# A change to a kernel

A Trainium2 kernel in Tile for eight cores. Each change is traced through the code before it is run; then its result is given, and at the end why.

## The inputs

From the reference program:

~~~python
kernel_name = 'mk_seq_postln_d2_jaxref_r4_633cd6'
~~~

The reference program's inputs, by name, type and shape, before any split over the cores:

~~~text
L0_attn_x: bfloat16 [4, 1024, 256]
L0_attn_A: bfloat16 [16]
L0_attn_W_b: bfloat16 [16, 256]
L0_attn_b_b: bfloat16 [16]
L0_attn_W_c: bfloat16 [256, 16]
L0_attn_b_c: bfloat16 [256]
L0_attn_D: bfloat16 [256]
L0_attn_W_t: bfloat16 [1, 256]
L0_attn_b_t: bfloat16 [1]
L0_attn_W_o: bfloat16 [256, 256]
L0_attn_b_o: bfloat16 [256]
L0_ffn_Wg: bfloat16 [256, 8]
L0_ffn_W1: bfloat16 [8, 256, 512]
L0_ffn_b1: bfloat16 [8, 512]
L0_ffn_W2: bfloat16 [8, 512, 256]
L0_ffn_b2: bfloat16 [8, 256]
L1_attn_ln_w: bfloat16 [256]
L1_attn_ln_b: bfloat16 [256]
L1_attn_W_qkv: bfloat16 [256, 768]
L1_attn_b_qkv: bfloat16 [768]
L1_attn_W_proj: bfloat16 [256, 256]
L1_attn_b_proj: bfloat16 [256]
L1_ffn_w_gate: bfloat16 [704, 256]
L1_ffn_w_up: bfloat16 [704, 256]
L1_ffn_w_down: bfloat16 [256, 704]
~~~

## The kernel

This version passes the check below.

~~~python
from concourse import mybir
import concourse.bass as bass
dt = mybir.dt
BF, F32, I32, FR, H16 = dt.bfloat16, dt.float32, dt.int32, dt.float32r, dt.float16
AF = mybir.ActivationFunctionType
ALU = mybir.AluOpType
AX = mybir.AxisListType
G8 = [list(range(8))]
ALLAX = ("core_a", "core_b", "hbm")
def input_shard_spec():
    return {
        "L0_attn_x": (("core_a", "core_b"), None, None),
        "L1_ffn_w_gate": (ALLAX, None),
        "L1_ffn_w_up": (ALLAX, None),
        "L1_ffn_w_down": (ALLAX, None),
    }
def kernel(tc, ins, outs):
    nc = tc.nc
    V, S, GP, PE, SY = nc.vector, nc.scalar, nc.gpsimd, nc.tensor, nc.sync
    out = outs[0]
    from contextlib import ExitStack
    with ExitStack() as es:
        cst = es.enter_context(tc.tile_pool(name="cst", bufs=1))
        rvp = es.enter_context(tc.tile_pool(name="rvp", bufs=2))
        sm = es.enter_context(tc.tile_pool(name="sm", bufs=4))
        psS = es.enter_context(tc.tile_pool(name="psS", bufs=2, space=bass.MemoryType.PSUM))
        psG = es.enter_context(tc.tile_pool(name="psG", bufs=3, space=bass.MemoryType.PSUM))
        psO = es.enter_context(tc.tile_pool(name="psO", bufs=1, space=bass.MemoryType.PSUM))
        dr = es.enter_context(tc.tile_pool(name="dr", bufs=1, space=bass.MemoryType.DRAM))
        cnt = [0]
        def ct(shape, dtype=BF, name=None):
            cnt[0] += 1
            return cst.tile(shape, dtype, name=name or f"c{cnt[0]}")
        def gps(shape, dtype=F32):
            return psG.tile(shape, dtype, name="g", tag="g")
        es1 = ExitStack()
        s1 = es1.enter_context(tc.tile_pool(name="s1", bufs=1))
        def st1(shape, dtype=BF, name=None):
            return s1.tile(shape, dtype, name=name)
        pidv = V.partition_id()
        half_off = (pidv % 2) * 512
        partner = (pidv // 2) * 2 + 1 - (pidv % 2)
        ENG = mybir.EngineType
        early = ExitStack()
        early.enter_context(tc.manual_schedule(engines={ENG.PE, ENG.Activation, ENG.DVE, ENG.Pool}))
        xb = st1([128, 8, 256], name="xb")
        xin = ins["L0_attn_x"][0].rearrange("(j p) d -> p j d", p=128)
        SY.dma_start(out=xb[:, 0:4], in_=xin[:, 0:4])
        SY.dma_start(out=xb[:, 4:8], in_=xin[:, 4:8])
        identf = ct([128, 128], F32, name="identf")
        GP.memset(identf[:], 0.0)
        GP.affine_select(out=identf[:], in_=identf[:], compare_op=ALU.not_equal, fill=1.0, base=0,
                         pattern=[[-1, 128]], channel_multiplier=1)
        pexp = ct([128, 3], F32, name="pexp")
        V.memset(pexp[:, 0:2], -0.5)
        V.memset(pexp[:, 2:3], 0.5)
        wbt = st1([64, 256], name="wbt")
        V.memset(wbt[:], 0.0)
        wcb = st1([128, 2, 33], name="wcb")
        V.memset(wcb[:], 0.0)
        e32 = ct([1, 33], name="e32")
        V.memset(e32[:], 0.0)
        V.memset(e32[:, 32:33], 1.0)
        wz = ct([128, 512], name="wz")
        V.memset(wz[:], 0.5)
        ident = ct([128, 128], name="ident")
        V.tensor_copy(ident[:], identf[:])
        mask = ct([128, 2], F32, name="mask")
        V.tensor_reduce(out=mask[:], in_=identf[:].rearrange("p (g a j) -> p a g j", a=2, j=16), op=ALU.add, axis=AX.XY)
        warm = ct([128, 1], F32, name="warm")
        S.activation(warm[:], pexp[:, 0:1], AF.Exp)
        S.dma_start(out=wbt[0:16, :], in_=ins["L0_attn_W_b"][:, :])
        S.dma_start(out=wbt[32:48, :], in_=ins["L0_attn_W_t"][:, :].to_broadcast([16, 256]))
        wo = st1([128, 2, 256], name="wo")
        wg = ct([128, 2, 8], name="wg")
        Dt = ct([128, 2], name="Dt")
        At = ct([16, 1], name="At")
        btt = ct([16, 1], name="btt")
        bbr = ct([1, 16], name="bbr")
        bor = ct([1, 256], name="bor")
        lnw = ct([128, 2], name="lnw")
        lnb = ct([128, 2], name="lnb")
        with nc.allow_non_contiguous_dma(reason="small vectors"):
            SY.dma_start(out=bbr[:], in_=ins["L0_attn_b_b"][:].rearrange("(o p) -> o p", o=1))
            SY.dma_start(out=At[:], in_=ins["L0_attn_A"][:].rearrange("(p o) -> p o", o=1))
            SY.dma_start(out=btt[:], in_=ins["L0_attn_b_t"][:].rearrange("(p o) -> p o", o=1).to_broadcast([16, 1]))
            SY.dma_start(out=wo[:], in_=ins["L0_attn_W_o"][:, :].rearrange("(k p) d -> p k d", p=128))
            SY.dma_start(out=Dt[:], in_=ins["L0_attn_D"][:].rearrange("(k p) -> p k", p=128))
            SY.dma_start(out=bor[:], in_=ins["L0_attn_b_o"][:].rearrange("(o p) -> o p", o=1))
            SY.dma_start(out=wcb[:, :, 0:16], in_=ins["L0_attn_W_c"][:, :].rearrange("(k p) n -> p k n", p=128))
            SY.dma_start(out=wcb[:, :, 32:33], in_=ins["L0_attn_b_c"][:].rearrange("(k p o) -> p k o", p=128, o=1))
            SY.dma_start(out=wg[:], in_=ins["L0_ffn_Wg"][:, :].rearrange("(k p) e -> p k e", p=128))
            b1n = ct([32, 128], name="b1n")
            SY.dma_start(out=b1n[:], in_=ins["L0_ffn_b1"][:, :].rearrange("e (t p) -> (e t) p", p=128))
            w1 = cst.tile([128, 8, 2, 512], BF, name="w1", tag="w1")
            w2 = ct([128, 8, 4, 256], name="w2")
            for e in range(8):
                SY.dma_start(out=w1[:, e], in_=ins["L0_ffn_W1"][e].rearrange("(k p) h -> p k h", p=128))
                SY.dma_start(out=w2[:, e], in_=ins["L0_ffn_W2"][e].rearrange("(k p) d -> p k d", p=128))
                if e == 1:
                    b2t = ct([8, 256], name="b2t")
                    SY.dma_start(out=b2t[:], in_=ins["L0_ffn_b2"][:, :])
            SY.dma_start(out=lnw[:], in_=ins["L1_attn_ln_w"][:].rearrange("(k p) -> p k", p=128))
            SY.dma_start(out=lnb[:], in_=ins["L1_attn_ln_b"][:].rearrange("(k p) -> p k", p=128))
        wqkv = ct([128, 2, 768], name="wqkv")
        SY.dma_start(out=wqkv[:], in_=ins["L1_attn_W_qkv"][:, :].rearrange("(k p) c -> p k c", p=128))
        bqn = ct([6, 128], name="bqn")
        SY.dma_start(out=bqn[:], in_=ins["L1_attn_b_qkv"][:].rearrange("(t p) -> t p", p=128))
        wpn = ct([128, 2, 256], name="wpn")
        wpj = ins["L1_attn_W_proj"]
        SY.dma_start(out=wpn[:], in_=wpj[:, :].rearrange("(k p) c -> p k c", p=128))
        bpr = ct([1, 256], name="bpr")
        SY.dma_start(out=bpr[:], in_=ins["L1_attn_b_proj"][:].rearrange("(o p) -> o p", o=1))
        fw = ct([128, 3, 176], name="fw")
        for i, nm in enumerate(("gate", "up", "down")):
            src = ins["L1_ffn_w_" + nm][:, :].flatten().rearrange("(p f) -> p f", p=128)
            SY.dma_start(out=fw[:, i, :], in_=src)
        ones = ct([1, 512], name="ones")
        GP.memset(ones[:], 1.0)
        ha = st1([33, 512], FR, name="ha")
        GP.memset(ha[:].bitcast(F32), 0.0)
        GP.memset(ha[32:33, :].bitcast(F32), 1.0)
        def keep_warm(n, cols=512):
            for _ in range(n):
                d = gps([128, 512])
                PE.matmul(d[:, 0:cols], wz[:, 0:128], wz[:, 0:cols], start=True, stop=True)
        xT = st1([128, 2, 1024], name="xT")
        wbT = st1([128, 2, 64], name="wbT")
        woT = st1([128, 2, 256], name="woT")
        asc = ct([16, 2], F32, name="asc")
        bth = ct([16, 1], F32, name="bth")
        th = st1([16, 1024], F32, name="th")
        dec = st1([16, 1024], F32, name="dec")
        hs = st1([16, 1024], F32, name="hs")
        xts = []
        for hf in range(2):
            pt = psS.tile([128, 2, 512], BF, name="S", tag="S")
            for k in range(2):
                for j in range(4):
                    PE.transpose(pt[:, k, j * 128:(j + 1) * 128], xb[:, hf * 4 + j, k * 128:(k + 1) * 128], ident[:])
            if hf == 0:
                V.tensor_copy(xT[:, :, 0:512], pt[:])
                pw = gps([128, 2, 64], BF)
                for k in range(2):
                    PE.transpose(pw[:, k, :], wbt[:, k * 128:(k + 1) * 128], ident[0:64, 0:64])
                V.tensor_copy(wbT[:], pw[:])
                V.tensor_scalar(bth[:], btt[:], 0.5, None, ALU.mult)
                V.tensor_scalar(asc[:, 0:1], At[:], 0.495, None, ALU.mult)
                V.tensor_scalar(asc[:, 1:2], At[:], 0.505, None, ALU.mult)
            else:
                S.copy(xT[:, :, 512:1024], pt[:])
        pbs = []
        for hf in range(2):
            hsl = slice(hf * 512, (hf + 1) * 512)
            pb = gps([64, 512])
            PE.matmul(pb[:], wbT[:, 0, :], xT[:, 0, hsl], start=True, stop=False)
            PE.matmul(pb[0:16, :], bbr[:], ones[:], start=False, stop=False)
            PE.matmul(pb[:], wbT[:, 1, :], xT[:, 1, hsl], start=False, stop=True)
            S.activation(th[:, hsl], pb[32:48, :], AF.Tanh, bias=bth[:], scale=0.5)
            S.activation(dec[:, hsl], th[:, hsl], AF.Exp, bias=asc[:, 1:2], scale=asc[:, 0:1])
            pbs.append(pb)
            if hf == 0:
                pt = psS.tile([128, 2, 256], BF, name="S", tag="S")
                for k in range(2):
                    for m in range(2):
                        PE.transpose(pt[:, k, m * 128:(m + 1) * 128], wo[:, m, k * 128:(k + 1) * 128], ident[:])
        xTo = st1([128, 2, 512], FR, name="xTo")
        V.tensor_copy(xTo[:], xT[:, :, bass.ds(half_off, 512)])
        V.tensor_copy(woT[:], pt[:])
        Df = ct([128, 2], F32, name="Df")
        V.tensor_copy(Df[:], Dt[:])
        woD = st1([128, 2, 256], FR, name="woD")
        for k in range(2):
            V.tensor_scalar(woD[:, k], woT[:, k], Df[:, k:k + 1], None, ALU.mult)
        for k in range(2):
            GP.tensor_tensor(woD[:, k, k * 128:(k + 1) * 128], woD[:, k, k * 128:(k + 1) * 128], identf[:], ALU.add)
        V.tensor_tensor_scan(hs[:, 0:512], dec[:, 0:512], pbs[0][0:16, :], 0.0, ALU.mult, ALU.add)
        V.tensor_tensor_scan(hs[:, 512:1024], dec[:, 512:1024], pbs[1][0:16, :], hs[:, 511:512], ALU.mult, ALU.add)
        r2p = psO.tile([33, 256], F32, name="O", tag="O")
        for k in range(2):
            PE.matmul(r2p[:], wcb[:, k, :], woT[:, k, :], start=(k == 0), stop=False)
        PE.matmul(r2p[:], e32[:], bor[:], start=False, stop=True)
        R2 = st1([33, 256], FR, name="R2")
        S.copy(R2[:], r2p[:])
        V.tensor_copy(ha[0:16, :], hs[:, bass.ds(half_off, 512)])
        def ln_stats(src, nm, double=False):
            st = sm.tile([128, 6], F32, name="st", tag="st")
            V.bn_stats(st[:], src)
            mv = sm.tile([128, 2], F32, name="mv", tag="mv")
            V.bn_aggr(mv[:], st[:])
            if not double:
                ve = sm.tile([128, 1], F32, name="ve", tag="ve")
                V.tensor_scalar(ve[:], mv[:, 1:2], 1e-5, None, ALU.add)
                rs = sm.tile([128, 1], F32, name="rs", tag="rs")
                GP.tensor_tensor(rs[:], ve[:], pexp[:, 0:1], ALU.pow)
                return mv, rs
            ve = sm.tile([128, 3], F32, name="ve3", tag="ve3")
            V.tensor_scalar(ve[:, 0:1], mv[:, 1:2], 1e-5, None, ALU.add)
            V.tensor_scalar(ve[:, 1:3], mv[:, 1:2].to_broadcast([128, 2]), 1.0 + 1e-5, 1e-10, ALU.mult, ALU.add)
            rs = sm.tile([128, 3], F32, name="rs3", tag="rs3")
            GP.tensor_tensor(rs[:], ve[:], pexp[:], ALU.pow)
            return mv, rs
        acc = ct([128, 4, 256], F32, name="acc")
        x1T = ct([128, 2, 512], name="x1T")
        yps = []
        for hf in range(2):
            yp = psS.tile([128, 2, 256], F32, name="S", tag="S")
            for tt in range(2):
                tsl = slice((hf * 2 + tt) * 128, (hf * 2 + tt + 1) * 128)
                for k in range(2):
                    PE.matmul(yp[:, tt, :], xTo[:, k, tsl], woD[:, k, :], start=(tt == 0 and k == 0), stop=False)
            yps.append(yp)
        b1T = ct([128, 32], F32, name="b1T")
        pt = gps([128, 32], BF)
        PE.transpose(pt[:], b1n[:], ident[0:32, 0:32])
        S.copy(b1T[:], pt[:])
        keep_warm(2)
        lnv = []
        for hf in range(2):
            yp = yps[hf]
            for tt in range(2):
                tsl = slice((hf * 2 + tt) * 128, (hf * 2 + tt + 1) * 128)
                PE.matmul(yp[:, tt, :], ha[:, tsl], R2[:], start=False, stop=(tt == 1))
            mv = sm.tile([128, 2, 2], F32, name="mv2", tag="mv2")
            ve = sm.tile([128, 2], F32, name="ve2", tag="ve2")
            for tt in range(2):
                st = sm.tile([128, 6], F32, name="st", tag="st")
                V.bn_stats(st[:], yp[:, tt, :])
                V.bn_aggr(mv[:, tt, :], st[:])
            V.tensor_scalar(ve[:], mv[:, :, 1], 1e-5, None, ALU.add)
            rs = sm.tile([128, 2], F32, name="rs2", tag="rs2")
            GP.tensor_tensor(rs[:], ve[:], pexp[:, 0:2], ALU.pow)
            lnv.append((mv, rs))
        def ln1(hf):
            mv, rs = lnv[hf]
            pt = gps([128, 2, 2, 128])
            for tt in range(2):
                t = hf * 2 + tt
                V.tensor_scalar(acc[:, t, :], yps[hf][:, tt, :], mv[:, tt, 0:1], rs[:, tt:tt + 1], ALU.subtract, ALU.mult)
                for k in range(2):
                    PE.transpose(pt[:, k, tt, :], acc[:, t, k * 128:(k + 1) * 128], identf[:])
            S.copy(x1T[:, :, hf * 256:(hf + 1) * 256].rearrange("p k (t c) -> p k t c", t=2), pt[:])
        keep_warm(5)
        ln1(0)
        ln1(1)
        es1.close()
        wk = es.enter_context(tc.tile_pool(name="wk", bufs=2, reuse_waits="tile"))
        scr = ct([128, 4, 8], F32, name="scr")
        sT = ct([8, 512], name="sT")
        def router(hf):
            lp = gps([128, 2, 8])
            for tt in range(2):
                tsl = slice((hf * 2 + tt) * 128, (hf * 2 + tt + 1) * 128)
                for k in range(2):
                    PE.matmul(lp[:, tt, :], x1T[:, k, tsl], wg[:, k, :], start=(k == 0), stop=(k == 1))
            yield
            lg = sm.tile([128, 2, 8], F32, name="lg", tag="lg")
            V.tensor_copy(lg[:], lp[:])
            t8 = sm.tile([128, 2, 8], F32, name="t8", tag="t8")
            for tt in range(2):
                V.max(t8[:, tt, :], lg[:, tt, :])
            nm = sm.tile([128, 2], F32, name="nm", tag="nm")
            V.tensor_scalar(nm[:], t8[:, :, 0], -1.0, None, ALU.mult)
            ee = sm.tile([128, 2, 8], F32, name="ee", tag="ee")
            for tt in range(2):
                S.activation(ee[:, tt, :], lg[:, tt, :], AF.Exp, bias=nm[:, tt:tt + 1])
            yield
            se = sm.tile([128, 2, 8], F32, name="se", tag="se")
            den = sm.tile([128, 2], F32, name="den", tag="den")
            for tt in range(2):
                V.scalar_tensor_tensor(se[:, tt, :], lg[:, tt, :], t8[:, tt, 1:2], ee[:, tt, :], ALU.is_ge, ALU.mult,
                                       accum_out=den[:, tt:tt + 1])
            rd = sm.tile([128, 2], F32, name="rd", tag="rd")
            V.reciprocal(rd[:], den[:])
            V.tensor_tensor(scr[:, 2 * hf:2 * hf + 2, :], se[:], rd[:].unsqueeze(2).to_broadcast([128, 2, 8]), ALU.mult)
            sb = sm.tile([128, 2, 8], BF, name="sb", tag="sb")
            V.tensor_copy(sb[:], scr[:, 2 * hf:2 * hf + 2, :])
            yield
            pt = gps([8, 2, 128], BF)
            for tt in range(2):
                PE.transpose(pt[:, tt, :], sb[:, tt, :], ident[:])
            V.tensor_copy(sT[:, hf * 256:(hf + 1) * 256], pt[:].rearrange("p a b -> p (a b)"))
            yield
            bp = gps([128, 2, 256])
            for tt in range(2):
                t = hf * 2 + tt
                PE.matmul(bp[:, tt, :], sT[:, t * 128:(t + 1) * 128], b2t[:], start=True, stop=True)
            V.tensor_tensor(acc[:, 2 * hf:2 * hf + 2, :], bp[:], acc[:, 2 * hf:2 * hf + 2, :], ALU.add)
        def moe(hf):
            csl = slice(hf * 256, (hf + 1) * 256)
            def h_half(e, i):
                if hf == 0 and i == 0:
                    hp = psS.tile([128, 2, 256], F32, name="S", tag="S")
                else:
                    hp = gps([128, 2, 256])
                hT = wk.tile([128, 2, 256], BF, name=f"hT{i}", tag=f"hT{i}", bufs=3)
                for a in range(2):
                    ht = 2 * i + a
                    for k in range(2):
                        PE.matmul(hp[:, a, :], w1[:, e, k, ht * 128:(ht + 1) * 128], x1T[:, k, csl], start=(k == 0), stop=(k == 1))
                for a in range(2):
                    ht = 2 * i + a
                    bias = b1T[:, e * 4 + ht:e * 4 + ht + 1]
                    if i == 0:
                        S.activation(hT[:, a, :], hp[:, a, :], AF.Relu, bias=bias)
                    else:
                        V.tensor_scalar(hT[:, a, :], hp[:, a, :], bias, 0.0, ALU.add, ALU.max)
                return hT
            def y(e, hTs):
                yp = gps([128, 2, 256])
                for tt in range(2):
                    for ht in range(4):
                        PE.matmul(yp[:, tt, :], hTs[ht // 2][:, ht % 2, tt * 128:(tt + 1) * 128], w2[:, e, ht, :],
                                  start=(ht == 0), stop=(ht == 3))
                for tt in range(2):
                    t = hf * 2 + tt
                    V.scalar_tensor_tensor(acc[:, t, :], yp[:, tt, :], scr[:, t, e:e + 1], acc[:, t, :], ALU.mult, ALU.add)
            prev = None
            for e in range(8):
                h0 = h_half(e, 0)
                yield
                h1 = h_half(e, 1)
                yield
                if prev is not None:
                    y(e - 1, prev)
                    yield
                prev = (h0, h1)
            y(7, prev)
            yield
        lnf = ct([128, 4], F32, name="lnf")
        wq = ct([128, 2, 768], H16, name="wq")
        bqT = ct([128, 6], F32, name="bqT")
        bvb = ct([128, 2], name="bvb")
        crow = ct([1, 256], name="crow")
        def attn_prep():
            V.tensor_copy(lnf[:, 0:2], lnw[:])
            V.tensor_copy(lnf[:, 2:4], lnb[:])
            GP.tensor_copy(wq[:], wqkv[:])
            pt = gps([128, 6], BF)
            PE.transpose(pt[:], bqn[:], ident[0:6, 0:6])
            V.tensor_copy(bqT[:], pt[:])
            V.tensor_copy(bvb[:], pt[:, 4:6])
            V.tensor_scalar(bqm[:], bqT[:, 0:2], 0.25, None, ALU.mult)
            GP.memset(QT[0][:].bitcast(F32), 0.0)
        def crow_prep():
            cp = gps([1, 256])
            for m in range(2):
                PE.matmul(cp[:], bvb[:, m:m + 1], wpn[:, m, :], start=(m == 0), stop=False)
            PE.matmul(cp[:], ones[:, 0:1], bpr[:], start=False, stop=True)
            V.tensor_copy(crow[:], cp[:])
        def quant_steps(src, dst, n, tg, eng, mul=V):
            nbuf = 1 if tg == "w" else 2
            nb = n // 16
            b3 = lambda ap: ap.rearrange("p (a b) -> p a b", b=16)
            am = wk.tile([128, nb], F32, name="am" + tg, tag="am" + tg, bufs=nbuf)
            V.tensor_reduce(out=am[:], in_=b3(src), op=ALU.max, axis=AX.X, apply_absolute_value=True)
            yield
            sc = wk.tile([128, nb], F32, name="sc" + tg, tag="sc" + tg, bufs=nbuf)
            V.tensor_scalar(sc[:], am[:], 1.0 / 6.0, 1e-12, ALU.mult, ALU.max)
            iv = wk.tile([128, nb], F32, name="iv" + tg, tag="iv" + tg, bufs=nbuf)
            V.reciprocal(iv[:], sc[:])
            yield
            xn = wk.tile([128, n], F32, name="xn" + tg, tag="xn" + tg, bufs=nbuf)
            V.tensor_tensor(b3(xn[:]), b3(src), iv[:].unsqueeze(2).to_broadcast([128, nb, 16]), ALU.mult)
            yield
            mg = wk.tile([128, n], F32, name="mg" + tg, tag="mg" + tg, bufs=nbuf)
            V.tensor_scalar(mg[:].bitcast(I32), xn[:].bitcast(I32), 0x7FFFFFFF, None, ALU.bitwise_and)
            V.tensor_scalar(mg[:], mg[:], 1.25, 4194304.0, ALU.max, ALU.mult)
            eng.tensor_tensor(xn[:], xn[:], mg[:], ALU.add)
            q = wk.tile([128, n], BF, name="q" + tg, tag="q" + tg, bufs=nbuf)
            eng.tensor_tensor(q[:], xn[:], mg[:], ALU.subtract)
            yield
            mul.tensor_tensor(b3(dst), b3(q[:]), sc[:].unsqueeze(2).to_broadcast([128, nb, 16]), ALU.mult)
        def quant(src, dst, n, tg, eng=GP, mul=V):
            for _ in quant_steps(src, dst, n, tg, eng, mul):
                pass
        wT = ct([128, 8, 544], name="wT")
        def ffn_prep():
            fq = ct([128, 528], name="fq")
            yield from quant_steps(fw[:].rearrange("p a b -> p (a b)"), fq[:], 528, "w", GP)
            dq = dr.tile([3, 88 * 256], BF, name="dq")
            SY.dma_start(out=dq[:].rearrange("a (p f) -> p a f", p=128), in_=fq[:].rearrange("p (a f) -> p a f", a=3))
            gu = ct([88, 2, 256], name="gu")
            SY.dma_start(out=gu[:], in_=dq[0:2, :].rearrange("a (p f) -> p a f", p=88))
            dn = ct([32, 704], name="dn")
            SY.dma_start(out=dn[:], in_=dq[2:3, :].rearrange("a (p f) -> (a p) f", p=32))
            ws = ct([128, 544], name="ws")
            GP.memset(ws[:, 512:544], 0.0)
            yield
            pt = gps([128, 2, 2, 88], BF)
            for a in range(2):
                for k in range(2):
                    PE.transpose(pt[:, a, k, :], gu[:, a, k * 128:(k + 1) * 128], ident[0:88, 0:88])
            V.tensor_copy(ws[:, 0:352].rearrange("p (a k j) -> p a k j", a=2, k=2), pt[:])
            yield
            pt = gps([128, 6, 32], BF)
            for k in range(6):
                w = 128 if k < 5 else 64
                PE.transpose(pt[0:w, k, :], dn[:, k * 128:k * 128 + w], ident[0:32, 0:32])
            V.tensor_copy(ws[:, 352:512].rearrange("p (k j) -> p k j", k=5), pt[:, 0:5, :])
            V.tensor_copy(ws[0:64, 512:544], pt[0:64, 5, :])
            with tc.collective(replica_groups=G8, shared_outs=[wT[:]], sems=1) as cc:
                (recv,) = cc.sems
                cc.remote_dma_broadcast_einops(wT[:], ws[:], remote_sem=recv, repeat="R p f -> S p R f")
                cc.wait_inc(recv, 16, acquire=[wT[:]])
        zn = ct([128, 4, 256], F32, name="zn")
        zc = ct([128, 4], F32, name="zc")
        KT = ct([128, 2, 1024], FR, name="KT")
        QT = [ct([128, 2, 8, 256], FR, name="QT"), None]
        qst = [None, None]
        Va = ct([128, 8, 16, 32], name="Va")
        GP.memset(Va[:], 0.0)
        GP.memset(Va[:, :, :, 16:17], 1.0)
        identr = ct([128, 128], FR, name="identr")
        GP.tensor_copy(identr[:], identf[:])
        znT = [ct([128, 2, 256], H16, name=f"znT{h}") for h in range(2)]
        evp = es.enter_context(tc.tile_pool(name="evp", bufs=1))
        ev = [None, None]
        oacc = ct([128, 4, 512], FR, name="oacc")
        def ln2(hf):
            mv = sm.tile([128, 2, 2], F32, name="mv2", tag="mv2")
            ve = sm.tile([128, 2, 3], F32, name="ve3", tag="ve3")
            rs = sm.tile([128, 2, 3], F32, name="rs3", tag="rs3")
            for tt in range(2):
                st = sm.tile([128, 6], F32, name="st", tag="st")
                V.bn_stats(st[:], acc[:, hf * 2 + tt, :])
                V.bn_aggr(mv[:, tt, :], st[:])
            V.tensor_scalar(ve[:, :, 1:3], mv[:, :, 1:2].to_broadcast([128, 2, 2]), 1.0 + 1e-5, 1e-10, ALU.mult, ALU.add)
            GP.tensor_tensor(rs[:, :, 1], ve[:, :, 1], pexp[:, 0:2], ALU.pow)
            V.tensor_scalar(ve[:, :, 0], mv[:, :, 1], 1e-5, None, ALU.add)
            yield
            pt = gps([128, 2, 256])
            for tt in range(2):
                t = hf * 2 + tt
                V.tensor_scalar(zn[:, t, :], acc[:, t, :], mv[:, tt, 0:1], rs[:, tt, 1:2], ALU.subtract, ALU.mult)
                for k in range(2):
                    PE.transpose(pt[:, k, tt * 128:(tt + 1) * 128], zn[:, t, k * 128:(k + 1) * 128], identf[:])
            for k in range(2):
                V.tensor_scalar(znT[hf][:, k, :], pt[:, k, :], lnf[:, k:k + 1], lnf[:, 2 + k:3 + k], ALU.mult, ALU.add)
            ev[hf] = evp.tile([128, 8, 512], H16, name="ev", tag="ev")
            with tc.collective(replica_groups=G8, shared_outs=[ev[hf][:]], sems=1) as cc:
                (recv,) = cc.sems
                cc.remote_dma_broadcast_einops(ev[hf][:], znT[hf][:].rearrange("p k t -> p (k t)"), remote_sem=recv,
                                               repeat="R p f -> S p R f")
                cc.wait_inc(recv, 16, acquire=[ev[hf][:]])
            GP.tensor_tensor(rs[:, :, 0:3:2], ve[:, :, 0:3:2], pexp[:, 0:3:2].unsqueeze(1).to_broadcast([128, 2, 2]), ALU.pow)
            GP.tensor_tensor(zc[:, 2 * hf:2 * hf + 2], rs[:, :, 0], rs[:, :, 2], ALU.mult)
            GP.tensor_scalar(zc[:, 2 * hf:2 * hf + 2], zc[:, 2 * hf:2 * hf + 2], 2.0, None, ALU.mult)
            yield
        bqm = ct([128, 2], F32, name="bqm")
        def kv(src, blk, act=False):
            kp = gps([128, 2, 256])
            for m in range(2):
                for k in range(2):
                    PE.matmul(kp[:, m, :], wq[:, k, 256 + m * 128:256 + (m + 1) * 128], src[:, k, :], start=(k == 0), stop=(k == 1))
            V.tensor_copy(KT[:, :, blk * 256:(blk + 1) * 256], kp[:])
            vp = gps([128, 2, 256])
            for tt in range(2):
                for k in range(2):
                    PE.matmul(vp[:, tt, :], src[:, k, tt * 128:(tt + 1) * 128], wq[:, k, 512:768], start=(k == 0), stop=(k == 1))
            vo = Va[:, 2 * blk:2 * blk + 2, :, 0:16]
            if act:
                S.copy(vo, vp[:].rearrange("p t (h d) -> p t h d", d=16))
            else:
                V.tensor_copy(vo, vp[:].rearrange("p t (h d) -> p t h d", d=16))
        def qprep():
            QT[1] = cst.tile([128, 2, 8, 256], FR, name="QTb", tag="w1")
            GP.memset(QT[1][:].bitcast(F32), 0.0)
        def qproj(hf, m, act=False):
            if m == 0:
                qst[hf] = cst.tile([128, 2, 256], FR, name="qst", tag="qst")
            qp = gps([128, 256])
            for k in range(2):
                PE.matmul(qp[:], wq[:, k, m * 128:(m + 1) * 128], znT[hf][:, k, :], start=(k == 0), stop=(k == 1))
            qo = qst[hf][:, m, :]
            if act:
                S.activation(qo, qp[:], AF.Identity, bias=bqm[:, m:m + 1], scale=0.25)
            else:
                V.tensor_scalar(qo, qp[:], bqT[:, m:m + 1], 0.25, ALU.add, ALU.mult)
            if m == 1:
                for h in range(8):
                    rows = slice(16 * h, 16 * h + 16)
                    SY.dma_start(out=QT[hf][rows, :, h, :].bitcast(F32), in_=qst[hf][rows, :, :].bitcast(F32))
        def job(ss, qo, qn, kts, first):
            nk = 256 // qn
            n = len(kts)
            return [dict(s=s_, ss=ss, qo=qo, qn=qn, kts=kts[g:g + nk], first=first, start=(g == 0), stop=(g + nk >= n))
                    for s_ in ss for g in range(0, n, nk)]
        def att_s(u):
            m, pr = u["s"] // 2, u["s"] % 2
            qo, qn = u["qo"], u["qn"]
            sp = psS.tile([128, 2, 512], F32, name="S", tag="S")
            nh = 512 // qn
            for b in range(2):
                j, h0 = (b, 4 * pr) if qn == 128 else (0, 4 * pr + 2 * b)
                kt = u["kts"][j]
                PE.matmul(sp[:, b, :], KT[:, m, kt * 128:(kt + 1) * 128], QT[qo // 256][:, m, h0:h0 + nh, qo % 256:qo % 256 + qn],
                          start=True, stop=True)
            P = wk.tile([128, 2, 512], BF, name="P", tag="P", bufs=6)
            S.activation(P[:], sp[:], AF.Exp, bias=-40.0)
            u["P"] = P
        curop = [None]
        def att_pv(u):
            s_, qn, qo = u["s"], u["qn"], u["qo"]
            ss = u["ss"]
            if u["start"] and s_ == ss[0]:
                curop[0] = psO.tile([128, len(ss), qn], F32, name="O", tag="O")
            op = curop[0][:, s_ - ss[0], :]
            for j, kt in enumerate(u["kts"]):
                for c in range(4):
                    b, o = (j, c * qn) if qn == 128 else (c // 2, (c % 2) * qn)
                    PE.matmul(op[32 * c:32 * c + 32], Va[:, kt, 4 * s_ + c, :], u["P"][:, b, o:o + qn],
                              start=(u["start"] and j == 0), stop=(u["stop"] and j == len(u["kts"]) - 1),
                              tile_position=(0, 32 * c))
            if u["stop"] and s_ == ss[-1]:
                ov = oacc[:, ss[0]:s_ + 1, qo:qo + qn]
                if u["first"]:
                    V.tensor_copy(ov, curop[0][:])
                else:
                    V.tensor_tensor(ov, curop[0][:], ov, ALU.add)
                return True
            return False
        pend = []
        hold = [0]
        def step(u):
            att_s(u)
            pend.append(u)
            hold[0] -= 1
            for _ in range(2):
                if len(pend) > 2 and hold[0] < 0 and att_pv(pend.pop(0)):
                    hold[0] = 2
        def units(hf, kts, first):
            return [u for ss in ((0, 1), (2, 3)) for u in job(ss, hf * 256, 256, kts, first)]
        def drain():
            while pend:
                att_pv(pend.pop(0))
        def run(g, n=10 ** 9):
            for _ in range(n):
                if next(g, "end") == "end":
                    return
        yout = ct([128, 4, 258], name="yout")
        GP.memset(yout[:, :, 256:258], 0.0)
        flg = ct([128, 4, 8], F32, name="flg")
        def tail(t, fast=False, check=True, last=False):
            lag = (2, 1, 8, 1, 2, 6, 4, 1) if last else (3, 2, 8, 2, 3, 6, 3, 2)
            po = gps([128, 16, 17])
            for s_ in range(4):
                PE.matmul(po[:, 4 * s_:4 * s_ + 4, :], oacc[:, s_, t * 128:(t + 1) * 128],
                          identr[:].rearrange("p (c d) -> p c d", d=32)[:, :, 0:17], start=(s_ == 0), stop=(s_ == 3))
            rl = sm.tile([128, 16], F32, name="rl", tag="rl")
            V.reciprocal(rl[:], po[:, :, 16])
            msa = wk.tile([128, 256], BF, name="msa", tag="msa")
            V.tensor_tensor(msa[:].rearrange("p (h d) -> p h d", d=16), po[:, :, 0:16],
                            rl[:].unsqueeze(2).to_broadcast([128, 16, 16]), ALU.mult)
            if check:
                lc = sm.tile([128, 16], F32, name="lc", tag="lc")
                V.tensor_scalar(lc[:], po[:, :, 16], 1e-30, 1e33, ALU.max, ALU.min)
                okc = sm.tile([128, 1], F32, name="okc", tag="okc")
                V.scalar_tensor_tensor(lc[:], lc[:], 1.0, po[:, :, 16], ALU.mult, ALU.is_equal, accum_out=okc[:])
                V.tensor_copy(yout[:, t, 256:257], okc[:])
            yield lag[0]
            pt = gps([128, 2, 128], BF)
            for k in range(2):
                PE.transpose(pt[:, k, :], msa[:, k * 128:(k + 1) * 128], ident[:])
            msT = wk.tile([128, 2, 128], BF, name="msT", tag="msT")
            V.tensor_copy(msT[:], pt[:])
            yield lag[1]
            pp = gps([128, 256])
            for m in range(2):
                PE.matmul(pp[:], msT[:, m, :], wpn[:, m, :], start=(m == 0), stop=False)
            PE.matmul(pp[:], ones[:, 0:128], crow[:], start=False, stop=True)
            y3 = wk.tile([128, 256], F32, name="y3", tag="y3")
            V.scalar_tensor_tensor(y3[:], zn[:, t, :], zc[:, t:t + 1], pp[:], ALU.mult, ALU.add)
            mv, rs = ln_stats(y3[:], "3")
            x3 = wk.tile([128, 256], F32, name="x3", tag="x3")
            V.tensor_scalar(x3[:], y3[:], mv[:, 0:1], rs[:], ALU.subtract, ALU.mult)
            xq = wk.tile([128, 256], BF, name="xq", tag="xq")
            quant(x3[:], xq[:], 256, "x", V if fast else GP, V if fast else GP)
            yield lag[2]
            pt = gps([128, 2, 128], BF)
            for k in range(2):
                PE.transpose(pt[:, k, :], xq[:, k * 128:(k + 1) * 128], ident[:])
            xqT = wk.tile([128, 2, 128], BF, name="xqT", tag="xqT")
            V.tensor_copy(xqT[:], pt[:])
            yield lag[3]
            hq = wk.tile([128, 704], BF, name="hq", tag="hq")
            hh = wk.tile([128, 704], F32, name="hh", tag="hh")
            steps = []
            for c in range(2):
                gp = gps([128, 352])
                for k in range(2):
                    PE.matmul(gp[:], xqT[:, k, :], wT[:, 4 * c:4 * c + 4, k * 88:(k + 1) * 88], start=(k == 0), stop=(k == 1))
                up = gps([128, 352])
                for k in range(2):
                    PE.matmul(up[:], xqT[:, k, :], wT[:, 4 * c:4 * c + 4, 176 + k * 88:176 + (k + 1) * 88], start=(k == 0), stop=(k == 1))
                tg = wk.tile([128, 352], F32, name="tg", tag="tg")
                S.activation(tg[:], gp[:], AF.Tanh, scale=0.5)
                V.scalar_tensor_tensor(tg[:], tg[:], 1.0, gp[:], ALU.add, ALU.mult)
                if fast and c == 1:
                    run(steps[0], 1)
                hc = hh[:, c * 352:(c + 1) * 352]
                V.scalar_tensor_tensor(hc, tg[:], 0.5, up[:], ALU.mult, ALU.mult)
                steps.append(quant_steps(hc, hq[:, c * 352:(c + 1) * 352], 352, "h", GP if c == 0 or not fast else V,
                                         V if fast else GP))
                run(steps[c], 3)
                if c == 0:
                    if not fast:
                        run(steps[0])
                    yield lag[4]
            if fast:
                run(steps[0])
                run(steps[1])
                yield 1
            else:
                run(steps[1], 1)
                yield lag[5]
                run(steps[1])
                yield lag[6]
            hqT = wk.tile([128, 6, 128], BF, name="hqT", tag="hqT")
            dp = None
            for lo, hi in (((0, 2), (2, 6)) if fast else ((0, 6),)):
                pt = gps([128, hi - lo, 128], BF)
                for k in range(lo, hi):
                    w = 128 if k < 5 else 64
                    PE.transpose(pt[0:w, k - lo, :], hq[:, k * 128:k * 128 + w], ident[:])
                S.copy(hqT[:, lo:min(hi, 5)], pt[:, 0:min(hi, 5) - lo])
                if hi == 6:
                    S.copy(hqT[0:64, 5], pt[0:64, 5 - lo])
                if not fast:
                    yield lag[7]
                if dp is None:
                    dp = gps([128, 256])
                for k in range(lo, hi):
                    w = 128 if k < 5 else 64
                    PE.matmul(dp[:], hqT[0:w, k, :], wT[0:w, :, 352 + k * 32:352 + (k + 1) * 32], start=(k == 0), stop=(k == 5))
            if last:
                yield 1
            y4 = wk.tile([128, 256], F32, name="y4", tag="y4")
            V.tensor_tensor(y4[:], dp[:], x3[:], ALU.add)
            mv, rs = ln_stats(y4[:], "4")
            (GP if last else V).tensor_scalar(yout[:, t, 0:256], y4[:], mv[:, 0:1], rs[:], ALU.subtract, ALU.mult)
            gather(t, check)
        rv2 = []
        orow = out[:].rearrange("b s d -> (b s) d").rearrange("(r t p) d -> t p r d", t=4, p=128)
        def gather(t, check):
            rv = rvp.tile([128, 8, 258], BF, name="rv", tag="rv")
            with tc.collective(replica_groups=G8, shared_outs=[rv[:]], sems=1) as cc:
                (recv,) = cc.sems
                cc.remote_dma_broadcast_einops(rv[:], yout[:, t, :], remote_sem=recv, repeat="R p f -> S p R f")
                cc.wait_inc(recv, 16, acquire=[rv[:]])
            SY.dma_start(out=orow[t], in_=rv[:, :, 0:256])
            if t == 2 and check:
                rv2.append(rv)
            elif check:
                V.tensor_copy(flg[:, t, :], rv[:, :, 256])
        def exact(t):
            for s_ in range(4):
                m, pr = s_ // 2, s_ % 2
                op = psO.tile([128, 128], F32, name="O", tag="O")
                for c in range(4):
                    sp = psS.tile([128, 2, 512], F32, name="S", tag="S")
                    for a in range(2):
                        PE.matmul(sp[:, a, :], QT[t // 2][:, m, 4 * pr + c, (t % 2) * 128:(t % 2 + 1) * 128], KT[:, m, a * 512:(a + 1) * 512],
                                  start=True, stop=True)
                    mx = sm.tile([128, 1], F32, name="mx", tag="mx")
                    V.tensor_reduce(out=mx[:], in_=sp[:].rearrange("p a b -> p (a b)"), op=ALU.max, axis=AX.X)
                    V.tensor_scalar(mx[:], mx[:], -1.0, None, ALU.mult)
                    P = wk.tile([128, 2, 512], BF, name="P", tag="P", bufs=6)
                    S.activation(P[:], sp[:], AF.Exp, bias=mx[:])
                    pt = gps([128, 8, 128], BF)
                    for kt in range(8):
                        PE.transpose(pt[:, kt, :], P[:, kt // 4, (kt % 4) * 128:(kt % 4 + 1) * 128], ident[:])
                    PT = wk.tile([128, 2, 512], BF, name="P", tag="P", bufs=6)
                    V.tensor_copy(PT[:].rearrange("p a b -> p (a b)"), pt[:].rearrange("p a b -> p (a b)"))
                    for kt in range(8):
                        PE.matmul(op[32 * c:32 * c + 32, :], Va[:, kt, 4 * s_ + c, :],
                                  PT[:, kt // 4, (kt % 4) * 128:(kt % 4 + 1) * 128], start=(kt == 0), stop=(kt == 7),
                                  tile_position=(0, 32 * c))
                V.tensor_copy(oacc[:, s_, t * 128:(t + 1) * 128], op[:])
        def partner_kv(hf, blk):
            zp = wk.tile([128, 2, 256], H16, name="zp", tag="zp", bufs=1)
            V.tensor_copy(zp[:].rearrange("p k t -> p (k t)"),
                          ev[hf][:, bass.ds(partner, 1), :].rearrange("p o f -> p (o f)"))
            kv(zp, blk)
        ra, rb = router(0), router(1)
        mA, mB = moe(0), moe(1)
        run(ra, 1)
        run(mA, 2)
        run(ra, 1)
        run(mA, 2)
        run(ra, 1)
        run(mA, 1)
        run(ra, 1)
        run(mA, 3)
        run(ra)
        run(mA, 2)
        run(rb, 1)
        run(mA, 1)
        run(rb, 1)
        run(mA, 3)
        run(rb, 1)
        run(mA, 2)
        attn_prep()
        run(mA, 1)
        run(rb, 1)
        run(mA, 3)
        run(rb)
        run(mA)
        la = ln2(0)
        run(la, 1)
        run(mB, 2)
        run(la)
        run(mB, 2)
        qproj(0, 0, True)
        kv(znT[0], 0, True)
        qproj(0, 1)
        run(mB, 5)
        u1 = units(0, [0, 1], True) + units(0, [2, 3], False)
        for n in range(4):
            step(u1[n])
            run(mB, 3)
        partner_kv(0, 1)
        run(mB)
        lb = ln2(1)
        run(lb, 1)
        for n in range(4, 16):
            step(u1[n])
            if n == 8:
                run(lb)
            if n == 11:
                kv(znT[1], 2)
                qprep()
            if n in (13, 14):
                qproj(1, n - 13)
        ffn = ffn_prep()
        crow_prep()
        jobs = [(t, kts, t > 1) for t, kts in ((0, [4, 5, 6, 7]), (1, [4, 5, 6, 7]), (2, list(range(8))), (3, list(range(8))))]
        uq = [u for t, kts, first in jobs for g in ([kts[:2], kts[2:]] if t == 0 else [kts])
              for u in job((0, 1, 2, 3), t * 128, 128, g, first)]
        live = []
        tails = {10: 0, 18: 1, 34: 2}
        heavy = False
        def unit(n):
            nonlocal heavy
            step(uq[n])
            heavy = False
            if n + 1 in tails:
                live.append([tail(tails[n + 1], last=(tails[n + 1] == 2)), 0])
            for lv in live:
                lv[1] -= 1
                if lv[1] <= 0:
                    lv[1] = next(lv[0], 10 ** 9)
                    heavy = True
        for n in range(8):
            unit(n)
            if n == 0:
                partner_kv(1, 3)
            if n in (1, 2, 3, 4, 6):
                run(ffn, 1)
        early.close()
        with tc.manual_schedule(engines={ENG.PE, ENG.Activation}):
            for n in range(8, 48):
                unit(n)
                if n in (14, 15):
                    run(ffn, 1)
            run(ffn)
            drain()
        with tc.manual_schedule(engines={ENG.PE, ENG.Activation, ENG.DVE, ENG.Pool}):
            t3 = tail(3, True)
            run(t3, 3)
            l2 = live[-1][0]
            for lv in live[:-1]:
                run(lv[0])
            run(l2, 3)
            run(t3, 1)
            run(l2)
            run(t3)
        V.tensor_copy(flg[:, 2, :], rv2[0][:, :, 256])
        fs = sm.tile([128, 1], F32, name="fs", tag="fs")
        V.tensor_reduce(out=fs[:], in_=flg[:].rearrange("p a b -> p (a b)"), op=ALU.add, axis=AX.X)
        onec = ct([128, 1], F32, name="onec")
        GP.memset(onec[:], 1.0)
        fp = gps([1, 1])
        PE.matmul(fp[:], fs[:], onec[:], start=True, stop=True)
        fi = ct([1, 1], I32, name="fi")
        V.tensor_scalar(fi[:], fp[:], -1.0, 65536.0, ALU.mult, ALU.add)
        bad = nc.values_load(fi[:], min_val=0, max_val=65536)
        with tc.If(bad > 0):
            for t in range(4):
                exact(t)
                run(tail(t, True, False))
~~~

## The check

Each version is built for the chip and then run in the instruction-level simulator with its race detector on. The run must end, and the outputs must be finite and agree with the reference within bounds. A version can fail by a data race, a semaphore race, a deadlock, NaN or inf, wrong values, a read of memory that it has not written, or a refusal by the build. The simulator fills memory that was never written with NaN and refuses most reads of bytes that still belong to an earlier tile. Tile gives a tile its slot at its first write; tiles of one tag take their slots in the order in which the code first writes them, while other ready work may be reordered; a deadlock over slots is found when the kernel is built.

## Change 1, to the kernel above

~~~diff
--- before.py
+++ after.py
@@ -542,7 +542,7 @@
         GP.memset(yout[:, :, 256:258], 0.0)
         flg = ct([128, 4, 8], F32, name="flg")
         def tail(t, fast=False, check=True, last=False):
-            lag = (2, 1, 8, 1, 2, 6, 4, 1) if last else (3, 2, 8, 2, 3, 6, 3, 2)
+            lag = (2, 1, 7, 1, 10 ** 8, 0, 1) if last else (2, 2, 8, 2, 2, 8, 1)
             po = gps([128, 16, 17])
             for s_ in range(4):
                 PE.matmul(po[:, 4 * s_:4 * s_ + 4, :], oacc[:, s_, t * 128:(t + 1) * 128],
@@ -572,10 +572,12 @@
             y3 = wk.tile([128, 256], F32, name="y3", tag="y3")
             V.scalar_tensor_tensor(y3[:], zn[:, t, :], zc[:, t:t + 1], pp[:], ALU.mult, ALU.add)
             mv, rs = ln_stats(y3[:], "3")
-            x3 = wk.tile([128, 256], F32, name="x3", tag="x3")
+            if fast:
+                yield 1
+            x3 = wk.tile([128, 256], F32, name="x3", tag="x3", bufs=3)
             V.tensor_scalar(x3[:], y3[:], mv[:, 0:1], rs[:], ALU.subtract, ALU.mult)
             xq = wk.tile([128, 256], BF, name="xq", tag="xq")
-            quant(x3[:], xq[:], 256, "x", V if fast else GP, V if fast else GP)
+            quant(x3[:], xq[:], 256, "x", V, V)
             yield lag[2]
             pt = gps([128, 2, 128], BF)
             for k in range(2):
@@ -595,27 +597,33 @@
                     PE.matmul(up[:], xqT[:, k, :], wT[:, 4 * c:4 * c + 4, 176 + k * 88:176 + (k + 1) * 88], start=(k == 0), stop=(k == 1))
                 tg = wk.tile([128, 352], F32, name="tg", tag="tg")
                 S.activation(tg[:], gp[:], AF.Tanh, scale=0.5)
+                if last and c == 1:
+                    yield 1
                 V.scalar_tensor_tensor(tg[:], tg[:], 1.0, gp[:], ALU.add, ALU.mult)
                 if fast and c == 1:
                     run(steps[0], 1)
                 hc = hh[:, c * 352:(c + 1) * 352]
                 V.scalar_tensor_tensor(hc, tg[:], 0.5, up[:], ALU.mult, ALU.mult)
-                steps.append(quant_steps(hc, hq[:, c * 352:(c + 1) * 352], 352, "h", GP if c == 0 or not fast else V,
-                                         V if fast else GP))
-                run(steps[c], 3)
+                eng = GP if c == 0 or last else V
+                steps.append(quant_steps(hc, hq[:, c * 352:(c + 1) * 352], 352, "h", eng, V if fast else eng))
                 if c == 0:
-                    if not fast:
-                        run(steps[0])
+                    run(steps[0], 3 if fast else 9)
                     yield lag[4]
             if fast:
+                run(steps[1], 3)
                 run(steps[0])
                 run(steps[1])
                 yield 1
+            elif last:
+                yield 1
+                run(steps[1], 2)
+                yield 1
+                run(steps[1], 2)
+                yield 1
+                run(steps[1])
             else:
-                run(steps[1], 1)
+                run(steps[1])
                 yield lag[5]
-                run(steps[1])
-                yield lag[6]
             hqT = wk.tile([128, 6, 128], BF, name="hqT", tag="hqT")
             dp = None
             for lo, hi in (((0, 2), (2, 6)) if fast else ((0, 6),)):
@@ -627,7 +635,7 @@
                 if hi == 6:
                     S.copy(hqT[0:64, 5], pt[0:64, 5 - lo])
                 if not fast:
-                    yield lag[7]
+                    yield lag[6]
                 if dp is None:
                     dp = gps([128, 256])
                 for k in range(lo, hi):
@@ -638,7 +646,7 @@
             y4 = wk.tile([128, 256], F32, name="y4", tag="y4")
             V.tensor_tensor(y4[:], dp[:], x3[:], ALU.add)
             mv, rs = ln_stats(y4[:], "4")
-            (GP if last else V).tensor_scalar(yout[:, t, 0:256], y4[:], mv[:, 0:1], rs[:], ALU.subtract, ALU.mult)
+            V.tensor_scalar(yout[:, t, 0:256], y4[:], mv[:, 0:1], rs[:], ALU.subtract, ALU.mult)
             gather(t, check)
         rv2 = []
         orow = out[:].rearrange("b s d -> (b s) d").rearrange("(r t p) d -> t p r d", t=4, p=128)
@@ -738,19 +746,17 @@
         uq = [u for t, kts, first in jobs for g in ([kts[:2], kts[2:]] if t == 0 else [kts])
               for u in job((0, 1, 2, 3), t * 128, 128, g, first)]
         live = []
-        tails = {10: 0, 18: 1, 34: 2}
-        heavy = False
+        tails = {12: 0, 20: 1, 35: 2}
         def unit(n):
-            nonlocal heavy
             step(uq[n])
-            heavy = False
             if n + 1 in tails:
                 live.append([tail(tails[n + 1], last=(tails[n + 1] == 2)), 0])
             for lv in live:
                 lv[1] -= 1
+            for lv in live:
                 if lv[1] <= 0:
                     lv[1] = next(lv[0], 10 ** 9)
-                    heavy = True
+                    break
         for n in range(8):
             unit(n)
             if n == 0:
@@ -766,16 +772,14 @@
             run(ffn)
             drain()
         with tc.manual_schedule(engines={ENG.PE, ENG.Activation, ENG.DVE, ENG.Pool}):
-            t3 = tail(3, True)
-            run(t3, 3)
-            l2 = live[-1][0]
             for lv in live[:-1]:
                 run(lv[0])
-            run(l2, 3)
-            run(t3, 1)
-            run(l2)
+            t2, t3 = live[-1][0], tail(3, True)
+            for g in (t2, t3, t2, t3, t2, t3, t2, t3, t2, t3, t3, t2, t3):
+                run(g, 1)
+            run(t2)
             run(t3)
-        V.tensor_copy(flg[:, 2, :], rv2[0][:, :, 256])
+            V.tensor_copy(flg[:, 2, :], rv2[0][:, :, 256])
         fs = sm.tile([128, 1], F32, name="fs", tag="fs")
         V.tensor_reduce(out=fs[:], in_=flg[:].rearrange("p a b -> p (a b)"), op=ALU.add, axis=AX.X)
         onec = ct([128, 1], F32, name="onec")
~~~

### Trace

1. The hunks, in order.
 - `lag` becomes two 7-tuples.
 - In `tail`, a fast tail yields after `ln_stats(y3)`. `x3` gets `bufs=3`, and the x quantisation runs wholly on V.
 - The last tail yields between `tanh` and its reader at c == 1. `eng` selects GP or V. `steps[1]` is cut into pieces (tags `amh`, `sch`, `ivh`, `xnh`, `mgh`, `qh`, two slots each).
 - `lag[7]` becomes `lag[6]`, and the last tail's output moves from GP to V.
 - `tails` starts later. `unit` advances at most one tail per unit, and `heavy` goes.
 - The final block interleaves t2 and t3. The `flg[:, 2, :]` copy moves inside it.

2. Lag indices. A normal tail uses lag 0, 1, 2, 3, 4, 5, 6. The last uses 0 to 4 and 6. The fast one uses 0 to 4. No index reaches 7. `heavy` has no reader left. Closed.

3. Is `oacc` complete before each tail reads it? Following `pend` and `hold`: `att_pv` of the last old unit returns True at step 1, so hold delays to step 4. Group t0's first half ends at step 5 and its second half at step 9. Unit 15 is popped at step 17, unit 31 at step 33. Tails start at n=11, 19 and 34, after 9, 17 and 33. t3 starts after `drain()`. Each read follows its write in program order, so the dependency is tracked.

4. The unit loop by hand.
 - t0: A n=11, B 13, C 15, D 23, E 25, F 27, G 35, H 36.
 - t1: A 19, B 21. It is due at 23, but t0 runs and breaks, so C is at 24, then D 32, E 34, F 37 (n=35 and 36 go to t0), G 45, H 46.
 - t2: A is due at 34, but t1, t0, t0 and t1 take 34 to 37, so A is at 38, B 40, C 41, yielding 7, hence due at 48, past the loop.
 - So t0 and t1 are finished and t2 has three segments done. `run(lv[0])` on the finished ones is empty.

5. `wT` readiness: `ffn` takes four quantisation yields and the DMA segment at n=1, 2, 3, 4, 6, a transpose segment at 14, and the rest with the collective at 15. The first use is E at 25. Closed.

6. The final sequence, with t2 segments D, E, F, F2 to F7 and t3 segments A, B, C1, C2, D, E, F, G:
 t2 D, t3 A, t2 E, t3 B, t2 F, t3 C1, t2 F2, t3 C2, t2 F3, t3 D, t3 E, t2 F4, t3 F, then t2 F5 to F7, then t3 G.

7. PSUM tag `g`, three slots. t2 F leaves `gp` and `up` open across the new yield. t3 C1 then writes `pp`, the third tile, and reads it in the same segment. t2 F2 reads `gp` and `up` before t3 D takes another `pt`. In t3 G, `dp` and the second `pt` make two. Three is never exceeded; no PE write waits on a later read.

8. Two-slot work tags.
 - `xq`: t2's is read in D before t3 C2 writes its own.
 - `xqT`: t2's ends in F, t3's begins in D.
 - `hh`: t2's lasts to F4 while t3's begins in E, so two.
 - `hq`: t2 and t3, two. At n=34 t0's (until 35) and t1's, two.
 - `tg`: t2's is open from F to F2, with no other in between.
 - `x3`: t0 from 15 to 36, t1 from 24 to 46, t2 from 41. At most two are live, and three slots are given.
 - Among `sm` tags of four, t3's `mv` and `rs` cross one yield.
 All fit.

9. Quantisation tags `h`. A call of `steps` writes am (1), sc and iv (2), xn (3), mg and q (4), dst (5).
 - t2 F3 runs calls 1 and 2: its `sch` is open.
 - t3 E runs three calls of `steps[0]`: a second `sch` is open.
 - t2 F4 runs 3 and 4: `qh` is open, `sch` still open.
 - t3 F runs call 4 of `steps[0]`, then `run(steps[1], 3)`, whose call 2 writes a third `sch`, while t2's is read only in F5 and t3's c=0 tile only in the following `run(steps[0])`.
 Two slots, two holders: is this a deadlock?

10. Who can free a slot? The writer `V.tensor_scalar(sc[:], ...)` is on DVE, in manual order. t3's c=0 holder is read by `mul` = V later on the same queue, so it cannot help. t2's holder is read in F5 by `mul.tensor_tensor(b3(dst), ...)`, and for `last` the fifth argument is `eng`, which is GP. On the Pool queue, the last operations ahead of it are t2's own add and subtract, from F4, and the add and subtract of t3's `steps[0]`, the latter fed by DVE's `mg` in `run(steps[0], 1)`, which precedes the blocked instruction. The t2 multiply needs its own `q` and `sc` and the already allocated `hq`. Pool can therefore run it while DVE waits, and the third `sch` gets that slot. The chain has no cycle.

11. The neighbours of step 10: `qh` holds t2's and t3's c=0 tiles; the c=1 tile is written after `run(steps[0])` has emitted its DVE multiply, ahead in DVE order. `xnh` and `mgh` of t2 and of t3's c=0 end with Pool operations that sit before any blocked point. `amh` and `ivh` have a reader ahead in the DVE queue. PE and ACT in F5 and later wait on `hq`, with nothing before them that needs the blocked write.

12. Operand legality: GP now multiplies `q`, `sc` and `hq`, all SBUF; PSUM tiles `gp`, `up` and `dp` are read by V and S only, in line with the Trainium skill's PSUM page, which bars GpSimd. The V write to `yout` is an SBUF one. Dtypes are unchanged.

13. `rv`, two slots: t1's copy to `flg` and its output DMA need nothing later. t2 takes one and t3 the other, and the moved `flg[:, 2, :]` copy reads t2's `rv` after both. It sits last on DVE, with no later `rv` waiting on it. `rv2[0]` is appended in t2's `gather`, before use.

14. Space: `x3` adds 1 KiB per partition. A rough total over `cst`, `wk`, `evp`, `rvp` and `sm` is about 200 KiB, against the roughly 208 KiB usable that the Trainium skill's SBUF page gives. The 1 KiB growth fits.

15. Values: the same arithmetic moves among engines and places. The fallback `tail(t, True, False)` holds two `sch` tiles at most. The riskiest access is the third `sch` in t3 F, closed by t2's multiply being on Pool with an independent queue; the remaining doubt is how the builder resolves slots across engines. The forecast is a pass.

Verdict before the run: it passes the check (chance of passing: 69 in 100).

### Result

The version passed the check.

## Why change 1 passed

A near version deadlocked:

~~~text
concourse.bass_interp.DeadlockException: Deadlock detected!
Tile g_2320 (needed by I-2321, InstMatmult from kernel.py::625) is waiting for a slot of tag 'g' (without tag= or offset=, a tile's tag is its name) of pool 'psG' (bufs=3); all of that tag's slots are held by g_2269, g_2294, g_2297.
Tile x3_2251 (needed by I-2252, InstTensorScalarPtr from kernel.py::576) is waiting for a slot of tag 'x3' (without tag= or offset=, a tile's tag is its name) of pool 'wk' (bufs=2); all of that tag's slots are held by x3_1642, x3_1972.
If the tiles on a line above must be live at the same time, raise bufs= for their tag or give some of them another tag.
[cut]
~~~

From that version to this one (the hunks that bear on the fault; 3 others are left out):

~~~diff
--- before.py
+++ after.py
@@ -543,5 +543,5 @@
         flg = ct([128, 4, 8], F32, name="flg")
         def tail(t, fast=False, check=True, last=False):
-            lag = (2, 1, 8, 1, 2, 6, 4, 1) if last else (3, 2, 8, 2, 3, 6, 3, 2)
+            lag = (2, 1, 7, 1, 10 ** 8, 0, 1) if last else (2, 2, 8, 2, 2, 8, 1)
             po = gps([128, 16, 17])
             for s_ in range(4):
@@ -573,8 +573,10 @@
             V.scalar_tensor_tensor(y3[:], zn[:, t, :], zc[:, t:t + 1], pp[:], ALU.mult, ALU.add)
             mv, rs = ln_stats(y3[:], "3")
-            x3 = wk.tile([128, 256], F32, name="x3", tag="x3")
+            if fast:
+                yield 1
+            x3 = wk.tile([128, 256], F32, name="x3", tag="x3", bufs=3)
             V.tensor_scalar(x3[:], y3[:], mv[:, 0:1], rs[:], ALU.subtract, ALU.mult)
             xq = wk.tile([128, 256], BF, name="xq", tag="xq")
-            quant(x3[:], xq[:], 256, "x", V if fast else GP, V if fast else GP)
+            quant(x3[:], xq[:], 256, "x", V, V)
             yield lag[2]
             pt = gps([128, 2, 128], BF)
@@ -601,20 +605,24 @@
                 hc = hh[:, c * 352:(c + 1) * 352]
                 V.scalar_tensor_tensor(hc, tg[:], 0.5, up[:], ALU.mult, ALU.mult)
-                steps.append(quant_steps(hc, hq[:, c * 352:(c + 1) * 352], 352, "h", GP if c == 0 or not fast else V,
-                                         V if fast else GP))
-                run(steps[c], 3)
+                eng = GP if c == 0 or last else V
+                steps.append(quant_steps(hc, hq[:, c * 352:(c + 1) * 352], 352, "h", eng, V if fast else eng))
                 if c == 0:
-                    if not fast:
-                        run(steps[0])
+                    run(steps[0], 3 if fast else 9)
                     yield lag[4]
             if fast:
+                run(steps[1], 3)
                 run(steps[0])
                 run(steps[1])
                 yield 1
+            elif last:
+                yield 1
+                run(steps[1], 2)
+                yield 1
+                run(steps[1], 2)
+                yield 1
+                run(steps[1])
             else:
-                run(steps[1], 1)
+                run(steps[1])
                 yield lag[5]
-                run(steps[1])
-                yield lag[6]
             hqT = wk.tile([128, 6, 128], BF, name="hqT", tag="hqT")
             dp = None
@@ -740,16 +748,14 @@
         live = []
         tails = {12: 0, 20: 1, 35: 2}
-        heavy = False
         def unit(n):
-            nonlocal heavy
             step(uq[n])
-            heavy = False
             if n + 1 in tails:
                 live.append([tail(tails[n + 1], last=(tails[n + 1] == 2)), 0])
             for lv in live:
                 lv[1] -= 1
+            for lv in live:
                 if lv[1] <= 0:
                     lv[1] = next(lv[0], 10 ** 9)
-                    heavy = True
+                    break
         for n in range(8):
             unit(n)
@@ -767,14 +773,12 @@
             drain()
         with tc.manual_schedule(engines={ENG.PE, ENG.Activation, ENG.DVE, ENG.Pool}):
-            t3 = tail(3, True)
-            run(t3, 3)
-            l2 = live[-1][0]
             for lv in live[:-1]:
                 run(lv[0])
-            run(l2, 3)
-            run(t3, 1)
-            run(l2)
+            t2, t3 = live[-1][0], tail(3, True)
+            for g in (t2, t3, t2, t3, t2, t3, t2, t3, t2, t3, t3, t2, t3):
+                run(g, 1)
+            run(t2)
             run(t3)
-        V.tensor_copy(flg[:, 2, :], rv2[0][:, :, 256])
+            V.tensor_copy(flg[:, 2, :], rv2[0][:, :, 256])
         fs = sm.tile([128, 1], F32, name="fs", tag="fs")
         V.tensor_reduce(out=fs[:], in_=flg[:].rearrange("p a b -> p (a b)"), op=ALU.add, axis=AX.X)
~~~

The rule, stated in the message, is that a tile waits while every slot of its tag is held; under a `manual_schedule` that lists DVE, DVE cannot pass a blocked write.

In the near version a normal tail's lags sum to 3+2+8+2+3+6+3+2 = 29. `tails = {12: 0, 20: 1, 35: 2}` starts tail 1 at n=19, so its last segment falls at 48, past the loop. Tail 2 has written `x3` at n=37. Then `run(t3, 3)` puts tail 3's `x3` write on DVE ahead of tail 1's `V.tensor_tensor(y4[:], dp[:], x3[:], ALU.add)`, which `run(lv[0])` emits later. That is x3_2251. Tail 0's own `y4` add was emitted at n=40, so with `bufs=2` the holders x3_1642 and x3_1972 are the tiles of tails 1 and 2. The `g` line follows: between that `x3` tile and tail 2's transpose into g_2320 in `run(l2, 3)`, the code takes three `g` tiles, tail 1's `dp` and tail 2's `gp` and `up`, and all three have DVE reads behind that write.

The passing version ends tail 1 at n=46, and `run(lv[0])` precedes any t3 segment. Tails 2 and 3 then hold two `x3` tiles, and `bufs=3` is spare. The kernel before the change started tail 1 at n=17, ending at 46.

The tightest new place is the third `sch` tile. It is kept by `V if fast else eng`: tail 2's multiply, which frees a slot, is on Pool, not behind DVE's blocked write.

On a chip. No chip run of this version is shown, and a pass in the simulator leaves that open.

The trace in hindsight. The forecast was right. Steps 4 and 8 close the near version's fault by placing tail 1's end at 46 and counting two live `x3` tiles; steps 9 and 10 close the tightest slot.

Step 10 miscounts an argument: the multiply's engine `mul` is the sixth argument of `quant_steps`, `V if fast else eng`, not the fifth; for `last` it is still GP, so the conclusion holds.

Step 12 is false in "GP now multiplies": before the change the non-fast multiply was already GP, by `V if fast else GP`, and the normal tail's c=1 one moves to V.

Step 13 is false in "It sits last on DVE, with no later `rv` waiting on it": `fs` follows on V, and the four fallback tails call `gather`, each taking an `rv`. They come after the copy, so no cycle forms.

Step 14's total of about 200 KiB is an estimate. The pass settles that space fits and that the slot resolution doubted in step 15 works.

To carry over. When interleaved generators under a manual schedule change start points or lags, recompute which one is unfinished at the loop's end, and check that no queue meets a new tile of a full tag before the reads that free a slot, unless one of those reads is on another queue and needs nothing behind the blocked write.
